# A change to a kernel

A Trainium2 kernel in raw Bass. Each change is traced through the code before it is run; then its result is given, and at the end why.

## The inputs

From the reference program:

~~~python
kernel_name = 'mk_audio_tower_d1_tok_audfeat1024_r4_1b0c00'
~~~

The reference program's inputs, by name, type and shape:

~~~text
x: float32 [16, 375, 256]
L0_tok_W: float32 [256, 768]
L0_tok_b: float32 [256]
L0_attn_Wi: float32 [768, 256]
L0_attn_conv_w: float32 [384, 1, 4]
L0_attn_conv_b: float32 [384]
L0_attn_Wg: float32 [768, 384]
L0_attn_bg: float32 [768]
L0_attn_forget_base: float32 [384]
L0_attn_Wo: float32 [256, 384]
L0_ffn_w1: float32 [1024, 256]
L0_ffn_b1: float32 [1024]
L0_ffn_w2: float32 [256, 1024]
L0_ffn_b2: float32 [256]
~~~

## The kernel

This version passes the check below. Parts that the changes do not touch are left out, as marked.

~~~python
from contextlib import ExitStack
import concourse.bass as bass
from concourse import mybir
ALU = mybir.AluOpType
ACT = mybir.ActivationFunctionType
F32 = mybir.dt.float32
F32R = mybir.dt.float32r
P = 128
NSEQ = 16
T_IN = 375
DIM = 256
SHIFTS = (0, 3, 6)
T = T_IN - SHIFTS[-1]
# ... lines 14 to 16 left out
NT = T // TT
KX = DIM // P
HID = 384
KH = HID // P
FF = 1024
KF = FF // P
# ... lines 23 to 25 left out
NTOK = 3
NJ = len(SHIFTS) * KX
# ... lines 28 to 32 left out
LN_EPS = 1e-5
BETA_EPS = 1e-6
GATE_C = -8.0
# ... lines 36 to 42 stand in the diff
BANK_T2 = (2, 3)
BANK_TOK = (7, 0, 1)
BANK_TOK_SECOND = (2, 3, 4)
BANK_E_FIRST = (5, 6, 4, 2, 3, 1, 5, 6)
BANK_E = (2, 3, 1, 5, 6, 4, 2, 3)
# ... lines 48 to 54 stand in the diff
BANK_E_LAST = (5, 6, 1, 2, 3, 4, 5, 6)
BANK_FFN_LAST = {-2: (2, 3, 4), -1: (7, 0, 1)}
BANK_U = (7, 0, 1)
# ... lines 58 to 61 left out
def need(eng, sem, value):
    if isinstance(value, int) and value <= 0:
        return
    eng.wait_ge(sem, value)
# ... lines 66 to 69 left out
def tok_banks(n):
    return BANK_TOK_SECOND if at(n, 1) else BANK_TOK
def e_banks(n):
# ... lines 73 to 79 stand in the diff
        def sem(name):
            return ctx.enter_context(nc.semaphore(name))
        ps = ctx.enter_context(nc.psum_tensor("ps", [P, 8, 512], F32))
        gw_h, gw_l = sb("gw_h", [P, 5, KX, DIM], F32R), sb("gw_l", [P, 5, KX, DIM], F32R)
        wi_h, wi_l = sb("wi_h", [P, KX, 2 * HID], F32R), sb("wi_l", [P, KX, 2 * HID], F32R)
        wg_h, wg_l = sb("wg_h", [P, KH, 2 * HID], F32R), sb("wg_l", [P, KH, 2 * HID], F32R)
        wo_h, wo_l = sb("wo_h", [P, KH, DIM], F32R), sb("wo_l", [P, KH, DIM], F32R)
        w1_sign = sb("w1_sign", [P, KX, FF], F32R)
        w2_sign = sb("w2_sign", [P, KF, DIM], F32R)
        par = sb("par", [P, S_COLS])
        row = sb("row", [P, 2, DIM])
        alpha1 = sb("alpha1", [P, KF])
        alpha2 = sb("alpha2", [P, DIM])
# ... lines 93 to 96 left out
        ones = sb("ones", [P, P])
        mhalf = sb("mhalf", [P, NT])
        ln_bias = sb("ln_bias", [P, 1])
        x_raw = sb("x_raw", [P, 2, KX, T_IN])
        v = sb("v", [P, 5, KX, TT])
        v_h, v_l = sb("v_h", [P, 5, KX, TT], F32R), sb("v_l", [P, 5, KX, TT], F32R)
        x_h, x_l = (a[:, :, :, :].rearrange("p j k t -> p (j k t)")[:, 0:KX * T_IN].rearrange("p (a b) -> p a b", a=KX)
                    for a in (v_h, v_l))
        h = sb("h", [P, NH, NT, DIM])
        sums = sb("sums", [P, 3, NT, DIM])
        outb, ffn_s = sums[:, 0:2], sums[:, 2]
        flat_sums = sums[:, :, :, :].rearrange("p s t d -> p (s t d)")
        stage_a = flat_sums[:, 0:KX * FF]
        xn = sb("xn", [P, NT, DIM])
        stats = [sb(f"stats{j}", [P, NT, 6]) for j in (0, 1)]
        moment = [sb(f"moment{j}", [P, NT, 5]) for j in (0, 1)]
        mean = [sb(f"mean{j}", [P, NT]) for j in (0, 1)]
        var_eps = [sb(f"var_eps{j}", [P, NT]) for j in (0, 1)]
        rstd = [sb(f"rstd{j}", [P, NT]) for j in (0, 1)]
        xa_h, xa_l = sb("xa_h", [P, KX, TP], F32R), sb("xa_l", [P, KX, TP], F32R)
# ... lines 117 to 122 stand in the diff
        beta = sb("beta", [P, KH, T])
        state = sb("state", [P, KH, T])
        flat_beta = beta[:, :, :].rearrange("p a b -> p (a b)")
        stage_o = flat_beta[:, 0:KH * DIM]
        flat_decay, flat_gate = (a[:, :, :, :].rearrange("p s a b -> p (s a b)") for a in (decay, gate))
        tok_r0, tok_r1, tok_r2, tok_dif = (flat_decay[:, k * KX * DIM:(k + 1) * KX * DIM] for k in range(NT + 1))
        tok_sum, tok_mix = (flat_gate[:, a:a + KX * DIM] for a in (KH * T, KH * T + KX * DIM))
        g = sb("g", [P, KF, T])
        stage_c, stage_b = (g[:, :, :].rearrange("p a b -> p (a b)")[:, 0:k] for k in (KH * 2 * HID, KF * DIM))
        g_h, g_l = sb("g_h", [P, KF, T], F32R), sb("g_l", [P, KF, T], F32R)
        flat_gh, flat_gl = (a[:, :, :].rearrange("p a b -> p (a b)") for a in (g_h, g_l))
        tok_wh, tok_wl = (a[:, 0:NJ * DIM].rearrange("p (j o) -> p j o", j=NJ) for a in (flat_gh, flat_gl))
        x1_h, x1_l = (a[:, NJ * DIM:NJ * DIM + KX * T_IN].rearrange("p (a b) -> p a b", a=KX)
                      for a in (flat_gh, flat_gl))
        y0_h, y0_l = (a[:, NJ * DIM:NJ * DIM + KH * T] for a in (flat_gh, flat_gl))
        u15_h, u15_l = (a[:, :, :, :].rearrange("p j k d -> p (j k d)")[:, 0:KH * TP].rearrange("p (a b) -> p a b", a=KH)
                        for a in (gw_h, gw_l))
        flat_uh, flat_ul = (a[:, :, :].rearrange("p a b -> p (a b)")[:, 0:KH * T] for a in (u_h, u_l))
        tok_raw = flat_decay[:, 0:NJ * DIM].rearrange("p (j o) -> p j o", j=NJ)
# ... lines 142 to 148 stand in the diff
        w_hi, w_lo, wi_lo, wg_lo = sem("w_hi"), sem("w_lo"), sem("wi_lo"), sem("wg_lo")
        sp_step, sp_exp = sem("sp_step"), sem("sp_exp")
# ... lines 151 to 157 stand in the diff
        tok_done, h_ready = sem("tok_done"), sem("h_ready")
        bn_ready = [sem("bn_ready1"), sem("bn_ready2")]
        sums_ready, terms_ready = [sem("sums1"), sem("sums2")], [sem("terms1"), sem("terms2")]
        veps_ready, rstd_ready = [sem("veps1"), sem("veps2")], [sem("rstd1"), sem("rstd2")]
        xn1_ready, t1_done, xa_hi, xa_lo = sem("xn1_ready"), sem("t1_done"), sem("xa_hi"), sem("xa_lo")
        gi_done = sem("gi_done")
        tap0_ready, taps, u_hi, u_lo = sem("tap0_ready"), sem("taps"), sem("u_hi"), sem("u_lo")
        gate_ready = sem("gate_ready")
        fg_done, tanh_ready = sem("fg_done"), sem("tanh_ready")
        decay_ready, sq_ready, ln_ready, beta_ready = (
            sem("decay_ready"), sem("sq_ready"), sem("ln_ready"), sem("beta_ready"))
        v_ready, xt_ready, scanned, y_ready, y_hi, y_lo = (
            sem("v_ready"), sem("xt_ready"), sem("scanned"), sem("y_ready"), sem("y_hi"), sem("y_lo"))
        att_done, h2_ready = sem("att_done"), sem("h2_ready")
        xn2_ready, t2_done, xb_hi, xb_lo = sem("xn2_ready"), sem("t2_done"), sem("xb_hi"), sem("xb_lo")
        ff1_done, g_ready, g_hi, g_lo = sem("ff1_done"), sem("g_ready"), sem("g_hi"), sem("g_lo")
        ffn_done, ffn_scaled, outb_ready, out_ready = (
            sem("ffn_done"), sem("ffn_scaled"), sem("outb_ready"), sem("out_ready"))
        def raw(a):
            return a.bitcast(F32)
# ... lines 178 to 205 left out
        def state_by_tile(a, b):
            flat = state[:, :, :].rearrange("p a b -> p (a b)")
# ... lines 208 to 222 left out
        def _(sp_eng):
            def load(n, p):
                need(sp_eng, x_split, n - 1)
                sp_eng.dma_start(x_raw[:, p], xT[n]).then_inc(in_x[p], 16)
            def store(n, p):
                need(sp_eng, out_ready, n + 1)
                sp_eng.dma_start(out[n], outb[0:TT, p]).then_inc(out_stored[p], 16)
            def store_tiles(n, p):
                for t in range(NT):
                    sp_eng.wait_ge(out_ready, n + 1 + t)
                    sp_eng.dma_start(out[n][:, t], outb[0:TT, p, t]).then_inc(out_stored[p], 16)
            load(0, 0)
            for k in range(NTOK):
                cols = slice(k * NJ // NTOK * DIM, (k + 1) * NJ // NTOK * DIM)
                sp_eng.dma_start(flat_decay[:, cols], wtokT[:, cols]).then_inc(in_tok[k], 16)
            load(1, 1)
            sp_eng.dma_start(row[:, :, :], rows.partition_broadcast(P)).then_inc(in_row, 16)
            sp_eng.dma_start(stage_i, wiT).then_inc(in_wi, 16)
# ... lines 241 to 250 stand in the diff
                if exists(i - 1):
                    store(i - 1, 1 - p)
            steps(body)
            store_tiles(NSEQ - 1, (NSEQ - 1) % 2)
            sp_eng.wait_ge(out_stored[0], 16 * (NSEQ // 2))
            sp_eng.wait_ge(out_stored[1], 16 * (NSEQ // 2 - 1 + NT))
        @block.gpsimd
        def _(pool):
            pool.memset(ident[:, :], 0.0).then_inc(ident_zero, 1)
            pool.memset(ones[:, :], 1.0).then_inc(consts_ready, 1)
            pool.memset(mhalf[:, :], -0.5).then_inc(consts_ready, 1)
            pool.memset(ln_bias[:, :], 0.25 * (1.0 + BETA_EPS)).then_inc(consts_ready, 1)
            for padded in (xa_h, xa_l, xb_h, xb_l):
                pool.memset(raw(padded[:, :, T:TP]), 0.0).then_inc(pads_ready, 1)
# ... lines 265 to 268 left out
            def split_x(n, p):
                pool.wait_ge(x_hi, n + 1)
                hi, lo = (x1_h, x1_l) if at(n, 1) else (x_h[:, :, :], x_l[:, :, :])
                pool.tensor_tensor(lo, x_raw[:, p], raw(hi), ALU.subtract).then_inc(x_split, 1)
            def x_differences(n, p):
                pool.wait_ge(in_x[p], 8 * (n - p) + 16)
                pool.wait_ge(x_split, n)
# ... lines 276 to 278 left out
                pool.tensor_tensor(v[:, 1], delays(x, 3), delays(x, 1), ALU.subtract).then_inc(x_diff, 1)
                pool.tensor_tensor(v[:, 2], delays(x, 4), delays(x, 2), ALU.subtract).then_inc(x_diff, 1)
                pool.tensor_tensor(v[:, 0], delays(x, 2), delays(x, 0), ALU.subtract).then_inc(x_diff, 1)
            def x_differences_late(n, p):
                x = x_raw[:, p]
                pool.tensor_tensor(v[:, 3], delays(x, 2), delays(x, 1), ALU.subtract).then_inc(x_diff, 1)
                pool.tensor_tensor(v[:, 4], delays(x, 3), delays(x, 2), ALU.subtract).then_inc(x_diff, 1)
            def terms_low(n):
                pool.wait_ge(x_hi, n + 1)
                pool.tensor_tensor(v_l[:, :, :, :].rearrange("p j k t -> p (j k t)"),
                                   v[:, :, :, :].rearrange("p j k t -> p (j k t)"),
                                   raw(v_h[:, :, :, :]).rearrange("p j k t -> p (j k t)"),
                                   ALU.subtract).then_inc(x_split, 1)
            def rsqrt(n, which, tiles=slice(0, NT)):
                pool.wait_ge(veps_ready[which], norm_step(n, which, tiles))
                pool.tensor_tensor(rstd[which][0:TT, tiles], var_eps[which][0:TT, tiles], mhalf[0:TT, tiles],
                                   ALU.pow).then_inc(rstd_ready[which], 1)
# ... lines 296 to 308 left out
            def body(i, p):
# ... lines 310 to 314 left out
                elif exists(i + 1) and not at(i, 0):
                    if at(i, NSEQ - 2):
                        pool.wait_ge(tok_done, tok_before(NSEQ))
                        for padded in (u15_h, u15_l):
                            pool.memset(raw(padded[:, :, T:TP]), 0.0).then_inc(pads_ready, 1)
# ... lines 320 to 328 left out
            def finish(n, p):
                pool.wait_ge(outb_ready, n + 1)
                pool.wait_ge(ffn_scaled, n + 1)
# ... lines 332 to 365 stand in the diff
            x_differences_late(3, 1)
            pool.wait_ge(in_row, 16)
            steps(body)
        @block.scalar
        def _(act):
            act.dma_start(par[:, :], params).then_inc(in_par, 16)
            act.wait_ge(sp_step, 2)
            act.activation(sp[:, 2], sp[:, 1], ACT.Exp, scale=-1.0).then_inc(sp_exp, 1)
            def hi_part(dst, src, arrived):
                act.wait_ge(arrived, 16)
                act.activation(dst, src, ACT.Copy).then_inc(w_hi, 1)
            def signs(sign, staged, arrived):
                act.wait_ge(arrived, 16)
                act.activation(sign[:, :, :].rearrange("p a b -> p (a b)"), staged[:, :], ACT.Sign).then_inc(
                    signs_ready, 1)
            def magnitudes(k, staged):
                act.wait_ge(signs_ready, k)
                act.activation(staged[:, :], staged[:, :], ACT.Abs).then_inc(abs_ready, 1)
            def x_part(n, p):
# ... lines 385 to 388 left out
                act.activation(dst, x_raw[:, p], ACT.Copy).then_inc(x_hi, 1)
            def terms_high(n):
                act.wait_ge(x_terms, 3 * (n - DIRECT) + 3)
                act.wait_ge(tok_done, tok_before(n))
                act.activation(v_h[:, :, :, :].rearrange("p j k t -> p (j k t)"),
                               v[:, :, :, :].rearrange("p j k t -> p (j k t)"), ACT.Copy).then_inc(x_hi, 1)
            def outer_weights(tap_scale, j):
                tap, scale = tap_scale
                cols = slice(tap * KX * DIM, (tap + 1) * KX * DIM)
                for dst, whole in ((gw_h, flat_gh), (gw_l, flat_gl)):
                    act.activation(dst[:, j].rearrange("p k d -> p (k d)"), raw(whole[:, cols]), ACT.Copy,
# ... lines 400 to 406 left out
                                   scale=scale).then_inc(gw_hi, 1)
            x_part(0, 0)
            for k in range(NTOK):
# ... lines 410 to 419 stand in the diff
                    act.wait_ge(t1_done, 2 * n + c + 1)
                    if c == 0:
                        need(act, gi_done, 6 * n)
                    act.activation(by_time(xa_h[:, c, 0:T]), by_tile(ps[:, banks[c], 0:T]), ACT.Copy).then_inc(xa_hi, 1)
            def last_tap(n, chunks=range(KH)):
                for c in chunks:
                    act.wait_ge(gi_done, 6 * n + c + 1)
                    if c == 0:
                        need(act, v_ready, n - 1)
                        need(act, u_lo, 3 * n)
                    act.activation(uc[:, n % 2, c], ps[:, BANK_U[c], 0:T], ACT.Identity,
                                   scale=par[:, S_CONVW + TAPS * c + 3:S_CONVW + TAPS * c + 4],
                                   bias=par[:, S_CONVB + c:S_CONVB + c + 1]).then_inc(tap0_ready, 1)
            def gate_gelu(n, p, chunks=GATE_ORDER):
                act.wait_ge(gi_done, 6 * n + 2 * KH)
                need(act, y_ready, y_before(n - 1))
                for c in chunks:
                    act.activation(gate[:, p, c], ps[:, BANK_GATE[c], 0:T], ACT.Gelu).then_inc(gate_ready, 1)
            def u_parts(n, chunks=range(KH)):
# ... lines 439 to 443 left out
                for c in chunks:
                    act.wait_ge(taps, 9 * n + 3 * (c + 1) if at(n, 0) or at(n, 1) or at(n, NSEQ - 1) else 9 * n + 6 + c + 1)
                    act.activation(u_terms(n)[0][:, c, 0:T], uc[:, n % 2, c], ACT.Copy).then_inc(u_hi, 1)
# ... lines 447 to 456 left out
            def xb_parts(n, banks=BANK_T2):
                for c in range(KX):
# ... lines 459 to 461 left out
                    act.activation(xb_h[:, c, 0:T], ps[:, banks[c], 0:T], ACT.Copy).then_inc(xb_hi, 1)
            def decays(n):
# ... lines 464 to 472 left out
                else:
                    act.wait_ge(decay_ready, 3 * n + 3)
                    need(act, xt_ready, n)
                    if at(n, 0):
                        act.wait_ge(w_lo, NTOK + 1)
# ... lines 478 to 506 left out
                    if k == 0:
                        need(act, att_done, 3 * n)
                    act.activation(y_by_tile(gated_parts(n)[0], a, b), state_by_tile(a, b), ACT.Copy).then_inc(y_hi, 1)
# ... lines 510 to 523 stand in the diff
                xa_parts(1, BANK_T1_SECOND)
                gates_tanh(0, [KH])
                magnitudes(2, stage_b)
                last_tap(1)
# ... lines 528 to 532 left out
                act.wait_ge(sp_step, SP_STEPS)
# ... lines 534 to 554 left out
            def body(i, p):
# ... lines 556 to 559 left out
                if at(i, 1):
# ... lines 561 to 565 left out
                    act.wait_ge(w_lo, NTOK + 1)
                    act.wait_ge(alpha_ready, 1)
# ... lines 568 to 604 left out
        def _(dve):
# ... lines 606 to 610 left out
            dve.wait_ge(in_par, 16)
# ... lines 612 to 619 left out
            def softplus_begin():
                sp_op(dve.memset(sp[:, 5], 0.0))
                dve.wait_ge(sp_exp, 1)
                sp_op(dve.tensor_scalar(sp[:, 3], sp[:, 2], 2.0, None, ALU.add))
                sp_op(dve.reciprocal(sp[:, 4], sp[:, 3]))
                sp_op(dve.tensor_tensor(sp[:, 2], sp[:, 2], sp[:, 4], ALU.mult))
                sp_op(dve.tensor_tensor(sp[:, 3], sp[:, 2], sp[:, 2], ALU.mult))
                for k in range(SP_TERMS, SP_SPLIT, -1):
                    series(k)
            def softplus_end():
                for k in range(SP_SPLIT, 0, -1):
                    series(k)
                sp_op(dve.scalar_tensor_tensor(out=sp[:, 4], in0=sp[:, 4], scalar=1.0, in1=sp[:, 2],
                                               op0=ALU.add, op1=ALU.mult))
                sp_op(dve.tensor_scalar(sp[:, 0], base, 0.0, 0.5 * GATE_C, ALU.max, ALU.mult))
                sp_op(dve.scalar_tensor_tensor(out=decay_c[:, :], in0=sp[:, 4], scalar=GATE_C, in1=sp[:, 0],
                                               op0=ALU.mult, op1=ALU.add))
                assert step[0] == SP_STEPS
            def lo_part(k, dst, src, hi):
                dve.wait_ge(w_hi, k)
# ... lines 640 to 646 stand in the diff
            def add_tok(n, p, tiles=range(NT)):
                for t in tiles:
                    dve.wait_ge(tok_done, 3 * n + t + 1)
                    if t == 0:
                        need(dve, outb_ready, n - NH + 1)
                    dve.tensor_tensor(h[0:TT, n % NH, t], ps[0:TT, tok_banks(n)[t], 0:DIM], row[0:TT, 0],
                                      ALU.add).then_inc(h_ready, 1)
                    dve.wait_ge(h_ready, 3 * n + t + 1)
                    dve.bn_stats(stats[0][0:TT, t], h[0:TT, n % NH, t]).then_inc(bn_ready[0], 1)
            def tok_outputs(n, stage):
                hn, pst = h[0:TT, n % NH], [ps[0:TT, b] for b in tok_banks(n)]
                done, had = tok_before(n), 3 * DIRECT + 8 * (n - DIRECT)
                m1, m2, m4 = pst[0][:, 0:DIM], pst[0][:, DIM:2 * DIM], pst[2][:, 0:DIM]
                m3, m0 = pst[1][:, 0:DIM], pst[1][:, DIM:2 * DIM]
# ... lines 661 to 665 left out
                if stage == 0:
# ... lines 667 to 669 left out
                    dve.tensor_tensor(hn[:, 1], hn[:, 0], m2, ALU.subtract).then_inc(h_ready, 1)
                    dve.tensor_tensor(hn[:, 2], hn[:, 0], m2, ALU.add).then_inc(h_ready, 1)
                    dve.wait_ge(tok_done, done + 4)
                    dve.wait_ge(h_ready, had + 3)
                    out(4, 1, dve.scalar_tensor_tensor(out=hn[:, 1], in0=m3, scalar=2.0, in1=hn[:, 1],
                                                       op0=ALU.mult, op1=ALU.add))
                    out(5, None, dve.tensor_tensor(hn[:, 0], m0, hn[:, 2], ALU.add))
                    out(6, 0, dve.tensor_tensor(hn[:, 0], m3, hn[:, 0], ALU.add))
                else:
                    dve.wait_ge(tok_done, done + 5)
                    out(7, None, dve.tensor_tensor(hn[:, 2], m4, hn[:, 2], ALU.add))
                    out(8, 2, dve.scalar_tensor_tensor(out=hn[:, 2], in0=m3, scalar=4.0, in1=hn[:, 2],
                                                       op0=ALU.mult, op1=ALU.add))
            def x_combine(n, p):
                k = n - DIRECT
                dve.wait_ge(x_diff, 5 * k + 5)
                dve.scalar_tensor_tensor(out=v[:, 0:3:2], in0=v[:, 0:2], scalar=-2.0, in1=v[:, 1:3],
                                         op0=ALU.mult, op1=ALU.add).then_inc(x_terms, 1)
                dve.scalar_tensor_tensor(out=v[:, 3], in0=v[:, 3], scalar=-2.0, in1=v[:, 4],
                                         op0=ALU.mult, op1=ALU.add).then_inc(x_terms, 1)
# ... lines 690 to 699 stand in the diff
                dve.scalar_tensor_tensor(out=tok_mix, in0=tok_r2, scalar=4.0, in1=tok_mix,
                                         op0=ALU.mult, op1=ALU.add).then_inc(tok_mixed, 1)
            def mix_differences():
                dve.wait_ge(tok_mixed, 3)
                dve.scalar_tensor_tensor(out=tok_dif, in0=tok_r1, scalar=-2.0, in1=tok_sum,
                                         op0=ALU.mult, op1=ALU.add).then_inc(tok_mixed, 1)
            def mixed_low(ks):
                for k in ks:
# ... lines 708 to 710 left out
                    dve.scalar_tensor_tensor(out=gw_l[:, j].rearrange("p k d -> p (k d)"), in0=src, scalar=scale,
                                             in1=raw(gw_h[:, j]).rearrange("p k d -> p (k d)"),
                                             op0=ALU.mult, op1=ALU.subtract).then_inc(gw_lo, 1)
            def moments(n, which, tiles=slice(0, NT)):
                st, mo = stats[which][0:TT, tiles], moment[which][0:TT, tiles]
                k = norm_step(n, which, tiles)
                dve.wait_ge(bn_ready[which], 3 * n + tiles.stop)
                dve.tensor_tensor(mo[:, :, 0:2], st[:, :, 1:3], st[:, :, 4:6], ALU.add).then_inc(sums_ready[which], 1)
                dve.tensor_tensor(mo[:, :, 2], st[:, :, 1], st[:, :, 4], ALU.subtract).then_inc(sums_ready[which], 1)
                dve.wait_ge(sums_ready[which], 2 * k)
                dve.tensor_scalar(mo[:, :, 3], mo[:, :, 1], 1.0 / DIM, LN_EPS, ALU.mult,
                                  ALU.add).then_inc(terms_ready[which], 1)
                dve.scalar_tensor_tensor(out=mo[:, :, 4], in0=mo[:, :, 2], scalar=0.25, in1=mo[:, :, 2],
                                         op0=ALU.mult, op1=ALU.mult).then_inc(terms_ready[which], 1)
                dve.tensor_scalar(mean[which][0:TT, tiles], mo[:, :, 0], 0.5, None, ALU.mult).then_inc(
                    terms_ready[which], 1)
                dve.wait_ge(terms_ready[which], 3 * k)
                dve.tensor_tensor(var_eps[which][0:TT, tiles], mo[:, :, 3], mo[:, :, 4], ALU.add).then_inc(
                    veps_ready[which], 1)
            def norm(n, p, which, xn, ready, transposed, tiles=slice(0, NT)):
                dve.wait_ge(rstd_ready[which], norm_step(n, which, tiles))
                need(dve, transposed, 2 * n)
                for t in range(NT)[tiles]:
                    dve.tensor_scalar(xn[0:TT, t], h[0:TT, n % NH, t], mean[which][0:TT, t:t + 1],
                                      rstd[which][0:TT, t:t + 1], ALU.subtract, ALU.mult).then_inc(ready, 1)
            def xa_low(n, banks):
                for c in range(KX):
                    dve.wait_ge(xa_hi, 2 * n + c + 1)
                    dve.tensor_tensor(by_time(xa_l[:, c, 0:T]), by_tile(ps[:, banks[c], 0:T]),
                                      by_time(raw(xa_h[:, c, 0:T])), ALU.subtract).then_inc(xa_lo, 1)
# ... lines 741 to 748 left out
            def tap(n, c, d):
                w = S_CONVW + TAPS * c + 3 - d
                dve.scalar_tensor_tensor(out=uc[:, n % 2, c, d:T], in0=ps[:, BANK_U[c], 0:T - d],
                                         scalar=par[:, w:w + 1], in1=uc[:, n % 2, c, d:T],
                                         op0=ALU.mult, op1=ALU.add).then_inc(taps, 1)
            def conv_by_chunk(n):
                for c in range(KH):
                    if c == 2:
                        u_low(n, [0])
                    for d in range(1, TAPS):
                        if d == 1:
                            dve.wait_ge(tap0_ready, 3 * n + c + 1)
                        else:
                            dve.wait_ge(taps, 9 * n + 3 * c + d - 1)
                        tap(n, c, d)
                u_low(n, [1, 2])
            def u_low(n, chunks=range(KH)):
                for c in chunks:
                    dve.wait_ge(u_hi, 3 * n + c + 1)
                    uh, ul = u_terms(n)
                    dve.tensor_tensor(ul[:, c, 0:T], uc[:, n % 2, c], raw(uh[:, c, 0:T]), ALU.subtract).then_inc(u_lo, 1)
            def input_term(n):
                dve.wait_ge(tanh_ready, 6 * n + 6)
                dve.scalar_tensor_tensor(out=state[:, :, :], in0=state[:, :, :], scalar=1.0, in1=uc[:, n % 2],
                                         op0=ALU.add, op1=ALU.mult).then_inc(v_ready, 1)
            def xb_low(n, banks=BANK_T2):
                for c in range(KX):
                    dve.wait_ge(xb_hi, 2 * n + c + 1)
                    dve.tensor_tensor(xb_l[:, c, 0:T], ps[:, banks[c], 0:T], raw(xb_h[:, c, 0:T]),
                                      ALU.subtract).then_inc(xb_lo, 1)
# ... lines 779 to 785 left out
            def recur(n, chunks=range(KH)):
                dve.wait_ge(xt_ready, n + 1)
                for c in chunks:
                    dve.tensor_tensor_scan(state[:, c], decay[:, n % 2, c], state[:, c], 0.0, ALU.mult,
                                           ALU.add).then_inc(scanned, 1)
            def gated(n, p, k=0):
# ... lines 792 to 795 left out
                dve.tensor_tensor(state[:, a:b], state[:, a:b], gate[:, p, a:b], ALU.mult).then_inc(y_ready, 1)
            def y_low(n, k=0):
# ... lines 798 to 800 left out
                dve.tensor_tensor(y_by_tile(yl, a, b), state_by_tile(a, b), y_by_tile(raw(yh), a, b),
                                  ALU.subtract).then_inc(y_lo, 1)
            def ffn_low(n, half):
# ... lines 804 to 810 left out
                dve.tensor_tensor(g_l[:, a:b], g[:, a:b], raw(g_h[:, a:b]), ALU.subtract).then_inc(g_lo, 1)
            def add_att(n, p):
                banks = BANK_ATT_LAST if at(n, NSEQ - 1) else BANK_ATT
                for t in range(NT):
                    dve.wait_ge(att_done, 3 * n + t + 1)
                    dve.tensor_tensor(h[0:TT, n % NH, t], h[0:TT, n % NH, t], ps[0:TT, banks[t], 0:DIM],
                                      ALU.add).then_inc(h2_ready, 1)
# ... lines 818 to 820 left out
                moments(n, 1)
            def scale_ffn(n):
                dve.wait_ge(ffn_done, n + 1)
                need(dve, out_ready, n)
                for t in range(NT):
# ... lines 826 to 851 stand in the diff
                mixed_low((2,))
                x_combine(3, 1)
                scale_input(0)
                recur(0, range(0, 2))
                gated(0, 0, 0)
                recur(0, range(2, KH))
                gated(0, 0, 1)
# ... lines 859 to 868 stand in the diff
                for c in range(KH):
                    dve.wait_ge(decay_ready, 3 * n + c + 1)
                    ins = dve.tensor_tensor(beta[:, c], decay[:, n % 2, c], decay[:, n % 2, c], ALU.mult)
# ... lines 872 to 874 left out
                def input_chunk(c):
                    dve.wait_ge(tanh_ready, 6 * n + KH + c + 1)
                    dve.scalar_tensor_tensor(out=state[:, c], in0=state[:, c], scalar=1.0, in1=uc[:, n % 2, c],
                                             op0=ALU.add, op1=ALU.mult).then_inc(v_ready, 1)
                def scale_chunk(c):
# ... lines 880 to 882 left out
                    dve.tensor_tensor(state[:, c], state[:, c], beta[:, c], ALU.mult).then_inc(xt_ready, 1)
                def scan_chunk(c):
                    dve.wait_ge(xt_ready, n + 1 + c)
                    dve.tensor_tensor_scan(state[:, c], decay[:, n % 2, c], state[:, c], 0.0, ALU.mult,
                                           ALU.add).then_inc(scanned, 1)
                def gated_chunk(c):
# ... lines 889 to 891 left out
                    dve.tensor_tensor(state[:, c], state[:, c], gate[:, p, c], ALU.mult).then_inc(y_ready, 1)
                def low_chunk(c):
                    dve.wait_ge(y_hi, y_before(n) + 1 + c)
                    dve.tensor_tensor(y_chunk_by_tile(flat_ul, c), state_chunk_by_tile(c),
                                      y_chunk_by_tile(raw(flat_uh), c), ALU.subtract).then_inc(y_lo, 1)
# ... lines 897 to 993 left out
            for t in range(NT):
                dve.wait_ge(ffn_done, n + 1 + t)
                dve.tensor_tensor(ffn_s[0:TT, t], ffn_tile(n, t), alpha2[0:TT, :],
                                  ALU.mult).then_inc(ffn_scaled, 1)
                dve.wait_ge(ffn_scaled, n + 1 + t)
                dve.tensor_tensor(outb[0:TT, p, t], outb[0:TT, p, t], ffn_s[0:TT, t], ALU.add).then_inc(out_ready, 1)
        @block.tensor
        def _(pe):
# ... lines 1002 to 1005 left out
            def busy(bank, n):
                for _ in range(n):
                    pe.matmul(ps[:, bank, 0:P], ones[:, :], ones[:, :], start=True, stop=True)
            def A_first():
                def add(t, j, which):
# ... lines 1011 to 1017 stand in the diff
                            add(t, j, which)
                pe.wait_ge(x_hi, 1)
# ... lines 1020 to 1036 stand in the diff
                    pe.wait_ge(gw_hi, 7)
                    pe.wait_ge(gw_lo, 3)
                for m, j in enumerate(Y_TERMS):
                    bank, half = tok_banks(n)[(0, 0, 1, 1, 2)[m]], (0, 1, 0, 1, 0)[m]
                    if half == 0:
                        pe.wait_ge(tanh_ready, 6 * (n - 1) + (1, 0, 2, 0, 3)[m])
                    for k in range(KX):
                        vh, vl, gh, gl = v_h[:, j, k], v_l[:, j, k], gw_h[:, j, k], gw_l[:, j, k]
                        ins = split_product(ps[0:TT, bank, half * DIM:(half + 1) * DIM],
                                            [(vh, gh), (vh, gl), (vl, gh)], k == 0, k == KX - 1)
                    ins.then_inc(tok_done, 1)
            def A(n, tiles=range(NT)):
                if at(n, 0):
                    return A_first()
                pe.wait_ge(x_split, n + 1)
# ... lines 1052 to 1054 left out
                for t in tiles:
                    if not at(n, 1):
                        need(pe, tanh_ready, 6 * (n - 1) + t + (3 if at(n, 2) else 1))
                    for j in range(NJ):
                        xh, xl = (delayed(x, j % KX, t + j // KX) for x in xs)
                        ins = split_product(ps[0:TT, tok_banks(n)[t], 0:DIM],
                                            [(xh, tok_wh[:, j]), (xh, tok_wl[:, j]), (xl, tok_wh[:, j])],
                                            j == 0, j == NJ - 1)
                    ins.then_inc(tok_done, 1)
            def transposes(n, xn, ready, banks, done):
                for t in range(NT):
                    pe.wait_ge(ready, 3 * n + t + 1)
                    for c in range(KX):
                        ins = pe.transpose(ps[:, banks[c], t * TT:(t + 1) * TT], xn[0:TT, t, c * P:(c + 1) * P],
                                           ident[0:TT, 0:TT])
                        if t == NT - 1:
                            ins.then_inc(done, 1)
            def B(n, prev, ms=range(2 * KH)):
                for m in ms:
# ... lines 1074 to 1079 stand in the diff
                        pe.wait_ge(tanh_ready, m + 2 if m else KH)
                    bank = BANK_U[m] if m < KH else BANK_GATE[m - KH]
                    f0 = HID + m * P if m < KH else (m - KH) * P
                    for k in range(KX):
                        wh, wl = wi_h[:, k, f0:f0 + P], wi_l[:, k, f0:f0 + P]
                        if m == 0:
                            pe.wait_ge(xa_lo, 2 * n + k + 1)
                        ins = split_product(ps[:, bank, 0:TP], [(wh, xa_h[:, k]), (wl, xa_h[:, k]), (wh, xa_l[:, k])],
                                            k == 0, k == KX - 1)
                    ins.then_inc(gi_done, 1)
            def gate_part(n, m, k):
                wh, wl = wg_h[:, k, m * P:(m + 1) * P], wg_l[:, k, m * P:(m + 1) * P]
                uh, ul = u_terms(n)
                return split_product(ps[:, fg_banks(n)[m], 0:TP], [(wh, uh[:, k]), (wl, uh[:, k]), (wh, ul[:, k])],
# ... lines 1094 to 1200 left out
            def F(n):
# ... lines 1202 to 1207 left out
                split_product(ffn_tile(n, 1), ffn_pairs(1, 0, KF)).then_inc(ffn_done, 1)
# ... lines 1209 to 1244 left out
            busy(BANK_FFN, WARM_UP)
            A(0)
            A(1, (0, 1))
# ... lines 1248 to 1254 stand in the diff
            pe.wait_ge(pads_ready, 6)
            def body(i, p):
                if at(i, 0):
# ... lines 1258 to 1282 left out
                    F_low(i - 1, 3)
                    return
                C_forget(i)
# ... lines 1286 to 1298 stand in the diff
                    D(0, -1)
                    A(2, (1, 2))
                    pe.wait_ge(alpha_ready, 2)
# ... lines 1302 to 1322 left out
def chunked(a, k):
    import numpy as np
    return np.ascontiguousarray(a.reshape(k, P, a.shape[1]).transpose(1, 0, 2).reshape(P, k * a.shape[1]))
def kernel(x, L0_tok_W, L0_tok_b, L0_attn_Wi, L0_attn_conv_w, L0_attn_conv_b, L0_attn_Wg, L0_attn_bg,
           L0_attn_forget_base, L0_attn_Wo, L0_ffn_w1, L0_ffn_b1, L0_ffn_w2, L0_ffn_b2):
    import numpy as np
    import concourse.bacc as bacc
    from concourse.bass_utils import run_bass_kernel_spmd
    def cols(v):
        return np.asarray(v).reshape(-1, P).T
    conv_w = np.asarray(L0_attn_conv_w).reshape(KH, P, TAPS).transpose(1, 0, 2).reshape(P, KH * TAPS)
    order = [t for k in range(NT) for t in range(T_IN) if t // NR % NT == k]
    arrays = {
        "xT": np.ascontiguousarray(np.asarray(x).reshape(NSEQ, T_IN, KX, P).transpose(0, 3, 2, 1)[..., order]),
        "wtokT": chunked(np.asarray(L0_tok_W).T, NJ),
        "wiT": chunked(np.asarray(L0_attn_Wi).T, KX),
# ... lines 1339 to 1344 stand in the diff
        "rows": np.ascontiguousarray(np.stack([np.asarray(L0_tok_b), np.asarray(L0_ffn_b2)])),
    }
    nc = bacc.Bacc("TRN2", target_bir_lowering=False, num_devices=1)
    args = [nc.dram_tensor(name, a.shape, F32, kind="ExternalInput").ap() for name, a in arrays.items()]
    out = nc.dram_tensor("out", (NSEQ, TT, NT, DIM), F32, kind="ExternalOutput").ap()
    tower(nc, *args, out)
    r = run_bass_kernel_spmd(nc, [arrays], core_ids=[0])
    rows_first = np.asarray(r.results[0]["out"]).reshape(NSEQ, NQ, NR, NT, DIM)
    return np.ascontiguousarray(rows_first.transpose(0, 1, 3, 2, 4)).reshape(NSEQ, T, DIM)
~~~

## The check

Each version is built for the chip and then run in the instruction-level simulator with its race detector on. The run must end, and the outputs must be finite and agree with the reference within bounds. A version can fail by a data race, a semaphore race, a deadlock, NaN or inf, wrong values, a read of memory that it has not written, or a refusal by the build. The simulator fills memory that was never written with NaN and refuses most reads of bytes that still belong to an earlier tile. The race detector takes semaphore waits and drains, with what follows from them, as order. Queue order serves between TensorE's matmuls and transposes, except in the row-tile case below; on another engine it does not order a compute instruction's write after an earlier compute instruction's read, whatever the distance. It also counts as data races, when nothing orders them, two engines on one PSUM bank and 32-partition quadrant, reads included; two matmuls from different row tiles of one tiling mode into one bank and quadrant; and two Pool instructions in which different Q7 cores both read or both write the same 16 partitions, the cores being counted from each operand's start partition. A wait on an engine's compute instruction covers its earlier compute instructions. Most reads of SBUF or PSUM bytes last written under another tensor's name are refused, padding included.

## Change 1, to the kernel above

~~~diff
--- before.py
+++ after.py
@@ -36,7 +36,7 @@
 S_CONVW, S_CONVB, S_BG, S_BASE, S_B1 = 0, 12, 15, 21, 24
 S_COLS = 32
 WARM_UP = 11
-SP_STEPS, SP_TERMS, SP_SPLIT = 20, 9, 2
+SP_STEPS, SP_TERMS, SP_SPLIT = 20, 9, 9
 BANK_FG = (7, 0, 1, 5, 6, 4)
 BANK_FG_FIRST = (5, 6, 7, 4, 2, 3)
 BANK_FG_SECOND = (5, 6, 7, 0, 1, 4)
@@ -48,7 +48,7 @@
 BANK_T1 = (7, 0)
 BANK_T1_FIRST = (5, 6)
 BANK_T1_SECOND = (0, 1)
-BANK_ALPHA = (2, 3)
+BANK_ALPHA = 3
 BANK_E_NEXT_LAST = (7, 0, 1, 5, 6, 4, 7, 0)
 BANK_ATT_LAST = (1, 5, 6)
 BANK_T2_LAST = (7, 0)
@@ -73,7 +73,7 @@
     return BANK_E_FIRST if at(n, 0) else BANK_E_NEXT_LAST if at(n, NSEQ - 2) else BANK_E_LAST if at(n, NSEQ - 1) else BANK_E
 def at(i, k):
     return isinstance(i, int) and i == k
-def tower(nc, xT, wtokT, wiT, wgT, woT, w1T, w2T, params, rows, out):
+def tower(nc, xT, wtokT, wiT, wgT, woT, w1T, w1N, w2T, params, rows, out):
     with ExitStack() as ctx:
         def sb(name, shape, dt=F32):
             return ctx.enter_context(nc.sbuf_tensor(name, shape, dt))
@@ -117,6 +117,7 @@
         xb_h, xb_l = sb("xb_h", [P, KX, TP], F32R), sb("xb_l", [P, KX, TP], F32R)
         uc = sb("uc", [P, 2, KH, T])
         stage_i = uc[:, :, :, :].rearrange("p s a b -> p (s a b)")[:, 0:KX * 2 * HID]
+        wi_raw = stage_i.rearrange("p (a b) -> p a b", a=KX)
         u_h, u_l = sb("u_h", [P, KH, TP], F32R), sb("u_l", [P, KH, TP], F32R)
         gate = sb("gate", [P, 2, KH, T])
         decay = sb("decay", [P, 2, KH, T])
@@ -142,7 +143,7 @@
         in_x = [sem("in_x0"), sem("in_x1")]
         in_tok = [sem(f"in_tok{k}") for k in range(NTOK)]
         in_wi, in_wg, in_wo = sem("in_wi"), sem("in_wg"), sem("in_wo")
-        in_w1, in_w2, in_par, in_row = sem("in_w1"), sem("in_w2"), sem("in_par"), sem("in_row")
+        in_w1, in_w1n, in_w2, in_par, in_row = sem("in_w1"), sem("in_w1n"), sem("in_w2"), sem("in_par"), sem("in_row")
         out_stored = [sem("out_stored0"), sem("out_stored1")]
         consts_ready, ident_zero, ident_ready, pads_ready = (
             sem("consts_ready"), sem("ident_zero"), sem("ident_ready"), sem("pads_ready"))
@@ -151,7 +152,8 @@
         signs_ready = sem("signs_ready")
         folded = sem("folded")
         g_hi_last = sem("g_hi_last")
-        abs_ready, alpha_sum, alpha_ready = sem("abs_ready"), sem("alpha_sum"), sem("alpha_ready")
+        abs_ready, w1_summed, alpha_sum, alpha_ready = (
+            sem("abs_ready"), sem("w1_summed"), sem("alpha_sum"), sem("alpha_ready"))
         x_hi, x_split = sem("x_hi"), sem("x_split")
         x_diff, x_terms = sem("x_diff"), sem("x_terms")
         tok_mixed, gw_hi, gw_lo = sem("tok_mixed"), sem("gw_hi"), sem("gw_lo")
@@ -241,10 +243,12 @@
             sp_eng.dma_start(stage_c, wgT).then_inc(in_wg, 16)
             sp_eng.dma_start(stage_a, w1T).then_inc(in_w1, 16)
             sp_eng.dma_start(stage_o, woT).then_inc(in_wo, 16)
-            sp_eng.wait_ge(w_hi, NTOK + 2)
+            sp_eng.wait_ge(w_hi, NTOK + 3)
             sp_eng.wait_ge(wg_lo, KH)
             sp_eng.dma_start(stage_b, w2T).then_inc(in_w2, 16)
             load(2, 0)
+            sp_eng.wait_ge(signs_ready, 1)
+            sp_eng.dma_start(stage_a, w1N).then_inc(in_w1n, 16)
             def body(i, p):
                 if exists(i + 3):
                     load(i + 3, 1 - p)
@@ -332,34 +336,30 @@
                 pool.tensor_tensor(outb[0:TT, p], outb[0:TT, p], ffn_s[0:TT], ALU.add).then_inc(out_ready, 1)
             def fold_w2():
                 half = KF * DIM // 2
-                pool.wait_ge(abs_ready, 2)
+                pool.wait_ge(abs_ready, 1)
                 for k in range(3):
                     pool.tensor_tensor(stage_b[:, 0:half], stage_b[:, 0:half], stage_b[:, half:2 * half],
                                        ALU.add).then_inc(folded, 1)
-                    pool.wait_ge(folded, k + 2)
+                    pool.wait_ge(folded, k + 1)
                     half //= 2
-            def fold_w1():
-                pool.wait_ge(abs_ready, 1)
-                pool.tensor_tensor(stage_a[:, 0:FF], stage_a[:, 0:FF], stage_a[:, FF:2 * FF],
-                                   ALU.add).then_inc(folded, 1)
             def wg_low(k):
-                pool.wait_ge(w_hi, NTOK + 2)
+                pool.wait_ge(w_hi, NTOK + 3)
                 pool.tensor_tensor(wg_l[:, k], stage_c[:, k * 2 * HID:(k + 1) * 2 * HID], raw(wg_h[:, k]),
                                    ALU.subtract).then_inc(wg_lo, 1)
-            split_x(0, 0)
-            split_x(1, 1)
-            pool.wait_ge(w_hi, NTOK + 1)
-            pool.tensor_tensor(wi_l[:, :, :].rearrange("p a b -> p (a b)"), stage_i,
-                               raw(wi_h[:, :, :]).rearrange("p a b -> p (a b)"), ALU.subtract).then_inc(wi_lo, 1)
+            def wi_low(k, part):
+                pool.wait_ge(w_hi, NTOK + 1 + k)
+                cols = slice(part * HID, (part + 1) * HID)
+                pool.tensor_tensor(wi_l[:, :, cols], wi_raw[:, :, cols], raw(wi_h[:, :, cols]), ALU.subtract).then_inc(wi_lo, 1)
             rsqrt(0, 0)
             pool.wait_ge(xn1_ready, NT)
+            wi_low(0, 1)
+            wi_low(1, 0)
             wg_low(1)
             wg_low(2)
             for padded in (u_h, u_l):
                 pool.memset(raw(padded[:, :, T:TP]), 0.0).then_inc(pads_ready, 1)
             rsqrt(1, 0)
             pool.wait_ge(xn1_ready, 2 * NT)
-            fold_w1()
             fold_w2()
             split_x(2, 0)
             x_differences(3, 1)
@@ -410,10 +410,11 @@
                 js = slice(k * NJ // NTOK, (k + 1) * NJ // NTOK)
                 hi_part(tok_wh[:, js], tok_raw[:, js], in_tok[k])
             x_part(1, 1)
-            hi_part(wi_h[:, :, :].rearrange("p a b -> p (a b)"), stage_i, in_wi)
             inner_weights((0, 1))
+            for part in (1, 0):
+                cols = slice(part * HID, (part + 1) * HID)
+                hi_part(wi_h[:, :, cols], wi_raw[:, :, cols], in_wi)
             hi_part(wg_h[:, :, :].rearrange("p a b -> p (a b)"), stage_c, in_wg)
-            signs(w1_sign, stage_a, in_w1)
             inner_weights((2,))
             def xa_parts(n, banks):
                 for c in range(KX):
@@ -510,14 +511,14 @@
             act.wait_ge(in_par, 16)
             xa_parts(0, BANK_T1_FIRST)
             act.preload_act_table_set("gelu_and_others")
-            magnitudes(1, stage_a)
             last_tap(0)
             u_parts(0, [0])
             hi_part(wo_h[:, :, :].rearrange("p a b -> p (a b)"), stage_o, in_wo)
             u_parts(0, [1])
-            signs(w2_sign, stage_b, in_w2)
+            signs(w1_sign, stage_a, in_w1)
             u_parts(0, [2])
             gate_gelu(0, 0)
+            signs(w2_sign, stage_b, in_w2)
             def first(i, p):
                 act.wait_ge(tok_mixed, 5)
                 gates_tanh(0, range(KH))
@@ -640,7 +641,11 @@
                 dve.tensor_tensor(dst, src, raw(hi), ALU.subtract).then_inc(w_lo, 1)
             def flat(a):
                 return a[:, :, :].rearrange("p a b -> p (a b)")
-            softplus_begin()
+            def split_x(n, p):
+                dve.wait_ge(x_hi, n + 1)
+                hi, lo = (x1_h, x1_l) if at(n, 1) else (x_h[:, :, :], x_l[:, :, :])
+                dve.tensor_tensor(lo, x_raw[:, p], raw(hi), ALU.subtract).then_inc(x_split, 1)
+            split_x(0, 0)
             for k in range(NTOK):
                 js = slice(k * NJ // NTOK, (k + 1) * NJ // NTOK)
                 lo_part(k + 1, tok_wl[:, js], tok_raw[:, js], tok_wh[:, js])
@@ -690,10 +695,11 @@
                 dve.wait_ge(x_terms, 3 * k + 2)
                 dve.scalar_tensor_tensor(out=v[:, 4], in0=delays(x_raw[:, p], 1), scalar=-2.0, in1=v[:, 4],
                                          op0=ALU.mult, op1=ALU.add).then_inc(x_terms, 1)
-            def mix_weights():
+            def mix_begin():
                 dve.tensor_tensor(tok_sum, tok_r0, tok_r2, ALU.add).then_inc(tok_mixed, 1)
                 dve.scalar_tensor_tensor(out=tok_mix, in0=tok_r1, scalar=2.0, in1=tok_r0,
                                          op0=ALU.mult, op1=ALU.add).then_inc(tok_mixed, 1)
+            def mix_end():
                 dve.wait_ge(tok_mixed, 1)
                 dve.tensor_tensor(tok_sum, tok_sum, tok_r1, ALU.add).then_inc(tok_mixed, 1)
                 dve.wait_ge(tok_mixed, 2)
@@ -826,26 +832,34 @@
                     ins = dve.tensor_tensor(ffn_s[0:TT, t], ffn_tile(n, t), alpha2[0:TT, :], ALU.mult)
                 ins.then_inc(ffn_scaled, 1)
             def wg_low(k):
-                dve.wait_ge(w_hi, NTOK + 2)
+                dve.wait_ge(w_hi, NTOK + 3)
                 dve.tensor_tensor(wg_l[:, k], stage_c[:, k * 2 * HID:(k + 1) * 2 * HID], raw(wg_h[:, k]),
                                   ALU.subtract).then_inc(wg_lo, 1)
-            mix_weights()
+            mix_begin()
+            split_x(1, 1)
+            mix_end()
             dve.wait_ge(in_row, 16)
             add_tok(0, 0)
             moments(0, 0)
-            wg_low(0)
             mix_differences()
             norm(0, 0, 0, xn, xn1_ready, t1_done)
+            wg_low(0)
             add_tok(1, 1, (0, 1))
             xa_low(0, BANK_T1_FIRST)
             add_tok(1, 1, (2,))
             moments(1, 0)
             conv_by_chunk(0)
             norm(1, 1, 0, xn, xn1_ready, t1_done)
+            softplus_begin()
             softplus_end()
             mixed_low((0, 1))
             xa_low(1, BANK_T1_SECOND)
-            lo_part(NTOK + 3, flat(wo_l), stage_o, flat(wo_h))
+            lo_part(NTOK + 4, flat(wo_l), stage_o, flat(wo_h))
+            dve.wait_ge(in_w1n, 16)
+            dve.tensor_reduce(alpha1[:, :], stage_a.rearrange("p (c d) -> p c d", c=KF), mybir.AxisListType.X, ALU.add,
+                              apply_absolute_value=True).then_inc(w1_summed, 1)
+            dve.wait_ge(w1_summed, 1)
+            dve.tensor_scalar(alpha1[:, :], alpha1[:, :], 1.0 / DIM, None, ALU.mult).then_inc(alpha_ready, 1)
             def first(i, p):
                 conv_by_chunk(1)
                 input_term(0)
@@ -859,10 +873,7 @@
                 y_low(0, 0)
                 y_low(0, 1)
                 dve.wait_ge(alpha_sum, 1)
-                dve.tensor_scalar(alpha1[:, :], ps[:, BANK_ALPHA[0], 0:2 * KF:2], 1.0 / DIM, None,
-                                  ALU.mult).then_inc(alpha_ready, 1)
-                dve.wait_ge(alpha_sum, 2)
-                dve.tensor_scalar(alpha2[:, :], ps[:, BANK_ALPHA[1], 0:DIM], 1.0 / FF, None,
+                dve.tensor_scalar(alpha2[:, :], ps[:, BANK_ALPHA, 0:DIM], 1.0 / FF, None,
                                   ALU.mult).then_inc(alpha_ready, 1)
             def last(i, p):
                 n = NSEQ - 1
@@ -1011,7 +1022,7 @@
                     xh, xl = (delayed(x, j % KX, t + j // KX) for x in (x_h, x_l))
                     pairs = [(xh, tok_wh[:, j]), (xh, tok_wl[:, j]), (xl, tok_wh[:, j])]
                     return split_product(ps[0:TT, BANK_TOK[t], 0:DIM], [pairs[w] for w in which],
-                                         j == 0 and 0 in which, j == NJ - 1 and 2 in which)
+                                         j == 0 and 0 in which, j == NJ - 1 and 1 in which)
                 def add_all(k, which):
                     for t in range(NT):
                         for j in range(k * NJ // NTOK, (k + 1) * NJ // NTOK):
@@ -1020,17 +1031,13 @@
                 for k in range(NTOK):
                     pe.wait_ge(w_hi, k + 1)
                     add_all(k, (0,))
-                pe.wait_ge(w_lo, 1)
-                add_all(0, (1,))
                 pe.wait_ge(x_split, 1)
-                add_all(0, (2,))
-                add_all(1, (2,))
-                pe.wait_ge(w_lo, 2)
-                add_all(1, (1,))
-                pe.wait_ge(w_lo, 3)
+                for k in range(NTOK):
+                    add_all(k, (2,))
+                pe.wait_ge(w_lo, NTOK)
                 for t in range(NT):
-                    for j in range(2 * NJ // NTOK, NJ):
-                        ins = add(t, j, (1, 2))
+                    for j in range(NJ):
+                        ins = add(t, j, (1,))
                     ins.then_inc(tok_done, 1)
             def A_terms(n):
                 if n == DIRECT:
@@ -1074,6 +1081,8 @@
                     held = {2: 5, 3: 3, 4: 4, 5: 2} if at(prev, 0) else {2: 2, 3: 6, 4: 7, 5: 5}
                     if exists(prev) and m in held:
                         pe.wait_ge(g_ready, 8 * prev + held[m] + 1)
+                    if at(n, 0) and m in (0, KH):
+                        pe.wait_ge(wi_lo, 1 + m // KH)
                     if at(n, 0) and m >= KH:
                         pe.wait_ge(h_ready, NT + m - KH + 1)
                     if at(n, 1) and m in (0, 3, 4):
@@ -1248,7 +1257,6 @@
             pe.wait_ge(ident_ready, 1)
             transposes(0, xn, xn1_ready, BANK_T1_FIRST, t1_done)
             A(1, (2,))
-            pe.wait_ge(wi_lo, 1)
             pe.wait_ge(pads_ready, 4)
             B(0, -1)
             pe.wait_ge(wg_lo, KH)
@@ -1286,13 +1294,9 @@
                 if at(i, 1):
                     C_input(i)
                     pe.wait_ge(consts_ready, 3)
-                    pe.wait_ge(folded, 4)
+                    pe.wait_ge(folded, 3)
                     pe.wait_ge(gate_ready, 6)
-                    for c in range(KF):
-                        ins = pe.matmul(ps[:, BANK_ALPHA[0], 2 * c:2 * c + 2], stage_a[:, c * P:(c + 1) * P],
-                                        ones[:, 0:2], start=True, stop=True)
-                    ins.then_inc(alpha_sum, 1)
-                    pe.matmul(ps[:, BANK_ALPHA[1], 0:DIM], ones[:, :], stage_b[:, 0:DIM], start=True,
+                    pe.matmul(ps[:, BANK_ALPHA, 0:DIM], ones[:, :], stage_b[:, 0:DIM], start=True,
                               stop=True).then_inc(alpha_sum, 1)
                     pe.wait_ge(w_lo, NTOK + 1)
                     A(2, (0,))
@@ -1339,6 +1343,7 @@
         "wgT": chunked(np.asarray(L0_attn_Wg).T, KH),
         "woT": chunked(np.asarray(L0_attn_Wo).T, KH),
         "w1T": chunked(np.asarray(L0_ffn_w1).T, KX),
+        "w1N": chunked(np.asarray(L0_ffn_w1), KF),
         "w2T": chunked(np.asarray(L0_ffn_w2).T, KF),
         "params": np.ascontiguousarray(np.concatenate(
             [conv_w, cols(L0_attn_conv_b), cols(L0_attn_bg), cols(L0_attn_forget_base), cols(L0_ffn_b1)], axis=1)),
~~~

### Trace

1. Diff, hunk by hunk.
- `SP_SPLIT` goes 2 to 9. `BANK_ALPHA` becomes bank 3 alone. `tower` gains `w1N`.
- `wi_raw` is a `[P, KX, 768]` view of `stage_i`, which lies in `uc`. New semaphores are `in_w1n` and `w1_summed`.
- SP: the `w_hi` wait becomes `NTOK + 3`; a second load fills `stage_a` after `signs_ready` 1.
- Pool: `fold_w1` and both early `split_x` calls go; `wi_low(k, part)` runs after `xn1_ready`.
- ACT: `wi_h` is made in two parts, 1 then 0; the signs of w1 move after `u_parts(0, [1])`; `magnitudes(1)` goes.
- DVE: `split_x(0)` and `split_x(1)` arrive; softplus moves later; `mix_weights` splits in two; `alpha1` comes from a `tensor_reduce`.
- PE: the `A_first` order and stop flag change; `wi_lo` is waited for inside `B`; the alpha1 matmuls go.
- Host: `w1N` is added.

2. `SP_SPLIT`: `softplus_begin` runs `range(9, 9, -1)`, which is empty, and `softplus_end` runs k = 9..1. The visible operations are 5 + 9 + 3 = 17, taking one step per `series`, so 20 leaves 3 in the left-out lines before. ACT's early `act.wait_ge(sp_step, 2)` sits at the head of its queue. If those three precede it on DVE, moving `softplus_begin` starves nothing; the lines are left out, though the count supports it.

3. `w_hi` counts: three tok parts give 3, wi part 1 gives 4, wi part 0 gives 5, wg gives 6, wo gives 7. `NTOK + 3` = 6 serves wg, and `lo_part(NTOK + 4` = 7 serves wo. The numbers agree.

4. `x_split`: DVE gives 1 and 2, Pool gives 3 from `split_x(2, 0)`. Can Pool's increment meet a wait meant for DVE's second? Pool first passes `pool.wait_ge(xn1_ready, 2 * NT)`, whose increments are in `norm(1, ...)`, behind `split_x(1, 1)` on DVE. That wait covers it. `load(2, 0)` waits for 1, when DVE has read `x_raw` slot 0 and ACT's read is covered by `x_hi`.

5. `A_first`: for each tile, term 0 with j = 0 starts, terms 2 follow, and terms 1 end with j = 5, where `1 in which` sets stop. The three tiles use banks 7, 0 and 1, so no start clears another group. `w_lo` 3 and `x_split` 1 cover the low parts. Sound.

6. `w1N` and `alpha1`: `chunked(w1, 8)` gives `[P, 2048]`, `stage_a` is KX * FF = 2048 columns. Row p, chunk c holds w1 row 128c + p, so the reduction over 256 gives `alpha1[p, c]` and 1/DIM scales it. The reload waits for `signs_ready` 1, after the Sign has read the first contents. `w1_summed` orders the in-place scaling, `in_w1n` 16 the read. For deadlock: ACT reaches `signs(w1_sign...)` after wo, which needs only `in_wo`; SP has issued that before its `w_hi` wait. DVE's wait on `in_w1n` follows its `xa_low(1)` and wo work, and `u_parts(0, [1])` needs `conv_by_chunk(0)`, earlier still. No cycle in the printed lines.

7. Fold counts: `abs_ready` is now incremented once, by `magnitudes(2, stage_b)` after `signs_ready` 2. `fold_w2` waits for 1, then `folded` 1, 2, 3, and PE waits for 3. `alpha_sum` has one increment and DVE waits for 1. `alpha_ready` is 1 after alpha1, 2 after alpha2. These match.

8. `B(0, -1)`: m = 0 waits `wi_lo` 1, m = 3 waits 2. For m < 3, `f0 = HID + m * P` takes columns 384..767, which is part 1, made first. For m ≥ 3, columns 0..383, part 0, made second. So the matmul operands themselves are covered.

9. The removed `pe.wait_ge(wi_lo, 1)` stood before all of `B` and covered the whole of Pool's read of `stage_i`. Who overwrites `stage_i`? It is columns 0..1535 of `uc`. `last_tap(0)` writes `uc[:, 0, c]`, each T = 375 − 6 = 369 columns: chunk 0 is 0..368, chunk 1 is 369..737, chunk 2 is 738..1106.

10. Which part reads those? `wi_low(1, 0)` reads `wi_raw[:, :, 0:384]`, flat columns 0..383 and 768..1151. Chunk 0 lies wholly inside the first, chunk 1 overlaps 369..383, chunk 2 overlaps 768..1106. `wi_low(0, 1)` reads 384..767 and 1152..1535.

11. What orders ACT's write of chunk 0 after Pool's `wi_low(1, 0)`? `last_tap(0)` with c = 0 has `act.wait_ge(gi_done, 6 * n + c + 1)` = 1; `need(act, v_ready, -1)` and `need(act, u_lo, 0)` emit nothing. `gi_done` 1 is m = 0 of `B(0)`, which waited for `wi_lo` 1 only: `wi_low(0, 1)`, not the next Pool instruction. m = 1 and 2 wait for no further `wi_lo`, so chunks 1 and 2 are equally loose.

12. Is there another route from `wi_low(1, 0)`? PE before m = 0: `pads_ready` 4 comes from the early xa/xb memsets; increments 5 and 6 are later Pool work that this wait does not need. `xa_lo` comes from DVE `xa_low(0)`, whose queue has waited on Pool only through `rstd_ready` of `rsqrt(0, 0)`, before `wi_low`. `A(1, (2,))` needs `x_split` 2, now from DVE. `ident_ready` is taken before `transposes(0)`, which precede `norm`-independent work; its increment is in left-out setup lines. ACT between `xa_parts(0, ...)` and `last_tap(0)` has only a table preload, `magnitudes(1)` having gone; `xa_parts` waits for `t1_done`, reached without `wi_lo`. `wg_lo` is waited for after `B(0)`. No route remains.

13. Consequence: ACT may write `uc[:, 0, 0]` while Pool still reads the raw `wi` there. Pool runs `wi_low(0, 1)` then `wi_low(1, 0)`, 768 elements each; PE starts m = 0 after the first, so timing may even overlap. Bad overlap would also corrupt `wi_l`, but the missing order is met before any output is compared.

14. Weighing: every other count closes. The missing order between Pool's read of `stage_i` columns 0..383 and ACT's write of `uc[:, 0, 0]` does not depend on values, and a detector that takes only waits and drains, with what follows from them, as order should report it. The forecast is a data race in SBUF.

Verdict before the run: it fails with a data race (chance of passing: 8 in 100).

### Result

The version failed with a data race.

~~~text
RaceCondition: Single-core race (core 0)
WRITE(uc) without proper synchronization with prior op READ(uc) which is Pool instruction #17, but this WRITE is only synchronized with Pool instructions through #16.
Prior Instruction I-154 :  PL TensorTensor wait:S[w_hi]>=5 out=[dt.float32r@wi_l_set:[[1536, 128], [768, 2], [1, 384]]] in=[dt.float32@uc_set:[[2214, 128], [768, 2], [1, 384]], dt.float32@wi_h_set:[[1536, 128], [768, 2], [1, 384]]] op=AluOpType.subtract  update:S[wi_lo]++1
Current Instruction I-525 : ACT Activation wait:S[gi_done]>=1 out=[dt.float32@uc_set:[[2214, 128], [1, 369]]] in=[dt.float32@ps_set+3584:[[4096, 128], [1, 369]], dt.float32@par_set+12:[[32, 128], [1, 1]], dt.float32@par_set+3:[[32, 128], [1, 1]], 0] func=ActivationFunctionType.Identity  update:S[tap0_ready]++1
~~~

## Trying a fix

Step 11 found this. Pool #17 is wi_low(1, 0), waiting w_hi>=5; the ACT write, waiting gi_done>=1, is last_tap(0) chunk 0, 369 columns, ordered only through #16, wi_low(0, 1). ACT needs wi_lo 2 before its first write; PE keeps its split waits.

~~~diff
--- before.py
+++ after.py
@@ -512,4 +512,5 @@
             xa_parts(0, BANK_T1_FIRST)
             act.preload_act_table_set("gelu_and_others")
+            act.wait_ge(wi_lo, 2)
             last_tap(0)
             u_parts(0, [0])
~~~

wi_lo 2 orders all three chunk writes, and the DVE taps behind tap0_ready, after both Pool reads; through w_hi 5 it also orders them after the ACT reads of stage_i. No cycle shows: Pool needs w_hi 5, already issued by ACT, and xn1_ready, which does not need last_tap. wi_lo has only two increments. The moved softplus or the w1N reload may hide a second fault in left-out lines, but the printed counts close. Chance of passing: 86 in 100.

The patched version passed the check.

The run confirms that `act.wait_ge(wi_lo, 2)` ahead of `last_tap(0)` leaves no race or deadlock that the check finds, and that the outputs agree; the patched version was not run on a chip. The patch cures the fault. It gives up the overlap of `last_tap(0)` with `wi_low(1, 0)`, and keeps the split waits in `B`. The later `last_tap(1)` follows the same wait, and the printed lines show no other place to mend.

## Why change 1 failed

The deciding rule, that between two engines only semaphore waits and drains, with what follows from them, give order, is the check's. Before the change one Pool subtraction read all of `stage_i`, and `pe.wait_ge(wi_lo, 1)` before `B` protected it. A chip would be exposed too: the Trainium skill's architecture page says engines run in parallel and synchronize only through semaphores, so ACT could overwrite raw weights before `wi_l` is formed (not run).

The trace in hindsight. The forecast was right, and steps 9 to 12 decided it.

The column ranges, the `w_hi` counts 3, 4, 5, 6, 7 and the fold counts recount correctly.

Step 2's attribution of the remaining 3 of 20 softplus steps rests on left-out lines, as do parts of step 12's claim that no route remains. The message settles the latter. The overlaps of chunks 1 and 2 in steps 10 and 11 are not in the message, which names the write of chunk 0 alone; the patched version orders all three chunks with one wait.

To carry over. When one subtraction over a staging buffer is split and its consumer waits only for the first piece, check every later overwrite of that buffer's bytes: the old single wait may also have released the storage for reuse.
